# A change to a kernel

A Trainium2 kernel in Tile. Each change is traced through the code before it is run; then its result is given, and at the end why.

## The inputs

The reference program's inputs, by name, type and shape:

~~~text
x: float32 [4, 56, 56, 96]
L0_conv_norm_w: float32 [96]
L0_conv_norm_b: float32 [96]
L0_conv_in_w: float32 [384, 96]
L0_conv_out_w: float32 [96, 192]
L0_conv_ssm_dtw: float32 [4, 192, 12]
L0_conv_ssm_dtb: float32 [4, 192]
L0_conv_ssm_xw: float32 [4, 44, 192]
L0_conv_ssm_Alog: float32 [4, 192, 16]
L0_conv_ssm_D: float32 [4, 192]
L0_conv_dir_w: float32 [4]
L0_conv_norm2_w: float32 [96]
L0_conv_norm2_b: float32 [96]
L0_conv_ffn_w1: float32 [384, 96]
L0_conv_ffn_b1: float32 [384]
L0_conv_ffn_w2: float32 [96, 384]
L0_conv_ffn_b2: float32 [96]
L1_conv_dw_w: float32 [96, 1, 3, 3]
L1_conv_dw_b: float32 [96]
L1_conv_bn1_g: float32 [96]
L1_conv_bn1_b: float32 [96]
L1_conv_bn1_m: float32 [96]
L1_conv_bn1_v: float32 [96]
L1_conv_pw_w: float32 [96, 96]
L1_conv_pw_b: float32 [96]
L1_conv_bn2_g: float32 [96]
L1_conv_bn2_b: float32 [96]
L1_conv_bn2_m: float32 [96]
L1_conv_bn2_v: float32 [96]
L1_conv_ln_g: float32 [96]
L1_conv_ln_b: float32 [96]
L1_conv_in_proj_w: float32 [384, 96]
L1_conv_conv_w: float32 [192, 1, 3, 3]
L1_conv_conv_b: float32 [192]
L1_conv_x_proj_w: float32 [4, 38, 192]
L1_conv_dt_w: float32 [4, 192, 6]
L1_conv_dt_b: float32 [4, 192]
L1_conv_A_logs: float32 [768, 16]
L1_conv_Ds: float32 [768]
L1_conv_out_norm_g: float32 [192]
L1_conv_out_norm_b: float32 [192]
L1_conv_out_proj_w: float32 [96, 192]
L1_conv_fus_w: float32 [96, 192]
L1_conv_fus_b: float32 [96]
L1_conv_fus_ln_g: float32 [96]
L1_conv_fus_ln_b: float32 [96]
L2_attn_Wqkv: float32 [96, 288]
L2_attn_bqkv: float32 [288]
L2_attn_Wff: float32 [96, 96]
L2_attn_bff: float32 [96]
L2_ffn_W1: float32 [384, 96]
L2_ffn_b1: float32 [384]
L2_ffn_W2: float32 [96, 384]
L2_ffn_b2: float32 [96]
L3_attn_Wqkv: float32 [96, 288]
L3_attn_bqkv: float32 [288]
L3_attn_Wff: float32 [96, 96]
L3_attn_bff: float32 [96]
L3_ffn_W1: float32 [384, 96]
L3_ffn_b1: float32 [384]
L3_ffn_W2: float32 [96, 384]
L3_ffn_b2: float32 [96]
~~~

## The kernel

This version passes the check below. Parts that the changes do not touch are left out, as marked.

~~~python
from contextlib import ExitStack
from itertools import chain
import numpy as np
import concourse.bass as bass
import concourse.tile as tile
from concourse import mybir
from concourse._compat import with_exitstack
from concourse.masks import make_identity
F32 = mybir.dt.float32
F16 = mybir.dt.float16
BF16 = mybir.dt.bfloat16
F8 = mybir.dt.float8e5
# ... lines 13 to 16 left out
HS = 56
L = HS * HS
C = 96
DI = 192
NS = 16
NE = 2
NG = 3
NQ = 4
NT = 112
CW = 448
CR = CW // HS
NCW = L // CW
# ... lines 29 to 39 stand in the diff
    def __init__(self, rows):
        self.rows, self.parts, self.at, self.n = rows, [], {}, 0
    def add(self, name, a):
        a = np.asarray(a)
        a = a.reshape(a.shape[0], -1)
        if a.shape[0] < self.rows:
            a = np.concatenate([a, np.zeros((self.rows - a.shape[0], a.shape[1]), a.dtype)], 0)
        self.at[name] = (self.n, a.shape[1])
        self.parts.append(a)
        self.n += a.shape[1]
    def array(self):
        return np.ascontiguousarray(np.concatenate(self.parts, 1))
# ... lines 52 to 54 left out
def lay_out(i):
    i = {k: np.asarray(v) for k, v in i.items()}
    c96, c128, w96, w128, q96, q128 = Cols(C), Cols(128), Cols(C), Cols(128), Cols(C), Cols(128)
    p0, p1 = "L0_conv_", "L1_conv_"
    for n in ("norm_w", "norm_b", "norm2_w", "norm2_b", "ffn_b2"):
        c96.add("0" + n, i[p0 + n][:, None])
    for n in (
        "dw_b bn1_g bn1_b bn1_m bn1_v pw_b bn2_g bn2_b bn2_m bn2_v ln_g ln_b fus_b fus_ln_g fus_ln_b"
    ).split():
        c96.add("1" + n, i[p1 + n][:, None])
    c96.add("1dw_w", i[p1 + "dw_w"].reshape(C, 9))
    for l in "23":
        c96.add(l + "bq", i[f"L{l}_attn_bqkv"][:C, None])
        c96.add(l + "bff", i[f"L{l}_attn_bff"][:, None])
        c96.add(l + "b2", i[f"L{l}_ffn_b2"][:, None])
        c128.add(l + "b1", i[f"L{l}_ffn_b1"].reshape(3, 128).T)
# ... lines 71 to 80 left out
    wd = np.zeros((2, 4, 128, WD), np.float32)
    for l, (xw, dw, db, al, dd) in enumerate(scan):
        r = RANK[l]
        for k in range(4):
# ... lines 85 to 89 left out
            wt = np.zeros((128, C), np.float32)
            for e in range(NE):
                wt[64 * e + 32 : 64 * e + 32 + r] = dw[k].T[:, C * e : C * e + C]
            bias = np.zeros((128, NE), np.float32)
# ... lines 94 to 104 left out
    ):
        c128.add(n + "a", v[:128])
        c128.add(n + "b", v[128:])
    w96.add("0in", _in_blocks(i[p0 + "in_w"].T))
    w96.add("1in", _in_blocks(i[p1 + "in_proj_w"].T))
    w96.add("0w1", i[p0 + "ffn_w1"].T)
# ... lines 111 to 119 left out
    for l in "23":
        w96.add(l + "qkv", i[f"L{l}_attn_Wqkv"])
        w96.add(l + "ff", i[f"L{l}_attn_Wff"])
        q96.add(l + "w1", i[f"L{l}_ffn_W1"].T)
        q128.add(l + "w2", i[f"L{l}_ffn_W2"].T.reshape(3, 128, C).transpose(1, 0, 2))
    bqkv = np.stack([i[f"L{l}_attn_bqkv"] for l in "23"])
    cols = {"c96": c96, "c128": c128, "w96": w96, "w128": w128, "q96": q96, "q128": q128}
    arrays = {"x": np.ascontiguousarray(i["x"]).reshape(NB, L, C), "bqkv": bqkv, "wd": wd}
    arrays.update({k: v.array() for k, v in cols.items()})
    return arrays, {k: v.at for k, v in cols.items()}
class Net:
    def __init__(self, ctx, tc, aps, at, out):
        self.tc, self.nc, self.aps, self.at, self.out = tc, tc.nc, aps, at, out
        pool = lambda name, **kw: ctx.enter_context(tc.tile_pool(name=name, **kw))
        self.const = pool("const", bufs=1)
        self.big = pool("big", bufs=1)
        self.psum = pool("psum", bufs=1, space=bass.MemoryType.PSUM)
        self.dram = pool("dram", bufs=1, space=bass.MemoryType.DRAM)
        self.setup()
        self.dg = None
        self.U = [self.big.tile([C, L], F32, name=f"U{e}") for e in range(NE)]
        self.Y = [self.big.tile([C, L], F32, name=f"Y{e}") for e in range(NE)]
        self.sp = pool("scan", bufs=2)
        self.wp = pool("work", bufs=2)
        d = lambda name, *shape: [self.dram.tile(list(shape), F32, name=f"{name}{i}") for i in range(NB)]
# ... lines 145 to 151 stand in the diff
        a, n = self.at[group][name]
        return self.tiles[group][:, a : a + n]
    def fold(self, name, w, g=None):
        nc = self.nc
        n = w.shape[1]
        o = self.const.tile([C, n], F32, name=name)
        if g is not None:
            nc.vector.tensor_scalar_mul(o, w, g)
            w = o
        ps = self.ps()
        nc.tensor.matmul(ps[:C, :n], self.avg96, w, start=True, stop=True)
        nc.vector.tensor_tensor(o, w, ps[:C, :n], ALU.subtract)
        return o
    def fold_bias(self, name, w, b, extra=None):
        nc = self.nc
        o = self.const.tile([128, 3], F32, name=name)
        ps = self.ps()
        for m in range(3):
            nc.tensor.matmul(ps[:, m : m + 1], w[:, 128 * m : 128 * m + 128], b, start=True, stop=True)
        if extra is None:
# ... lines 172 to 175 left out
    def small(self, name, rows, cols, *terms):
        nc = self.nc
        o = self.const.tile([rows, cols], F32, name=name)
        ps = self.ps()
        for i, (a, b) in enumerate(terms):
            nc.tensor.matmul(ps[:rows, :cols], a, b, start=i == 0, stop=i == len(terms) - 1)
        nc.vector.tensor_copy(o, ps[:rows, :cols])
        return o
    def setup(self):
        nc, tc, const = self.nc, self.tc, self.const
        par = self.par
        self.tiles = {}
        for g in ("c96", "c128", "w128"):
            t = const.tile(list(self.aps[g].shape), F32, name=g)
            nc.scalar.dma_start(t, self.aps[g])
            self.tiles[g] = t
        self.qkv = const.tile([C + 1, 2, 3 * C], F32, name="qkv")
        for n in range(2):
            nc.scalar.dma_start(self.qkv[C : C + 1, n, :], self.aps["bqkv"][n : n + 1, :])
        self.ident = const.tile([128, 128], F32, name="ident")
# ... lines 196 to 204 left out
        self.avg96 = const.tile([C, C], F32, name="avg96")
        nc.vector.memset(self.avg96, 1.0 / C)
        self.cen96 = const.tile([C, C], F32, name="cen96")
        nc.vector.tensor_tensor(self.cen96, self.ident[:C, :C], self.avg96, ALU.subtract)
        self.avg192 = const.tile([128, 1], F32, name="avg192")
# ... lines 210 to 216 left out
        self.eps = {}
        for e in (1e-5, 1e-6):
            self.eps[e] = const.tile([128, 1], F32, name=f"eps{int(1e6 * e + 0.5)}")
# ... lines 220 to 239 left out
        self.cscale = const.tile([128, 4], F32, name="cscale")
        nc.vector.memset(self.cscale, 1.0)
        nc.vector.tensor_copy(self.cscale[:NS], w[:NS])
        self.skip = []
# ... lines 244 to 256 left out
        for n, bias in (("bn1", "1dw_b"), ("bn2", "1pw_b")):
# ... lines 258 to 261 left out
            nc.vector.tensor_tensor(s, s, par("c96", f"1{n}_g"), ALU.mult)
            nc.vector.tensor_tensor(t, par("c96", bias), par("c96", f"1{n}_m"), ALU.subtract)
            nc.vector.tensor_tensor(t, t, s, ALU.mult)
            nc.vector.tensor_tensor(t, t, par("c96", f"1{n}_b"), ALU.add)
            bn[n] = (s, t)
        self.bn1 = bn["bn1"]
        self.w1q = const.tile([C, 2, 3, 128], F8, name="w1q")
        self.w2q = const.tile([128, 2, 3, C], F8, name="w2q")
        self.b1q = const.tile([128, 2, 3], F32, name="b1q")
        self.b2q = const.tile([C, 2], F32, name="b2q")
        with tc.tile_pool(name="stage", bufs=1) as st:
# ... lines 273 to 278 left out
            for n, l in enumerate("23"):
                t = st.tile([128, 3], F8, name="b1s")
                nc.vector.tensor_copy(t, par("c128", l + "b1"), saturate=False)
                nc.vector.tensor_copy(self.b1q[:, n, :], t)
                t = st.tile([C, 1], F8, name="b2s")
                nc.vector.tensor_copy(t, par("c96", l + "b2"), saturate=False)
                nc.vector.tensor_copy(self.b2q[:, n : n + 1], t)
            t = st.tile(list(self.aps["w96"].shape), F32, name="w96")
            nc.scalar.dma_start(t, self.aps["w96"])
            self.tiles["w96"] = t
            c96 = lambda n: par("c96", n)
            self.in_w = [
                self.fold("in0", par("w96", "0in"), c96("0norm_w")),
                self.fold("in1", par("w96", "1in"), c96("1ln_g")),
            ]
            self.in_b = [
                self.fold_bias("inb0", par("w96", "0in"), c96("0norm_b")),
                self.fold_bias("inb1", par("w96", "1in"), c96("1ln_b")),
            ]
            self.w1 = self.fold("w1", par("w96", "0w1"), c96("0norm2_w"))
            self.b1 = self.fold_bias("b1", par("w96", "0w1"), c96("0norm2_b"), par("c128", "0b1"))
            self.wff = const.tile([C, 2, C], F32, name="wff")
            self.wqt = const.tile([C, 2, C], F32, name="wqt")
            for n, l in enumerate("23"):
                f = st.tile([C, 3 * C], F32, name="qkvf")
                w = par("w96", l + "qkv")
                ps = self.ps()
                nc.tensor.matmul(ps[:C, : 3 * C], self.avg96, w, start=True, stop=True)
                nc.vector.tensor_tensor(self.qkv[:C, n], w, ps[:C, : 3 * C], ALU.subtract)
                ps = self.ps()
                nc.tensor.transpose(ps[:C, :C], self.qkv[:C, n, :C], self.ident[:C, :C])
                nc.vector.tensor_copy(self.wqt[:, n], ps[:C, :C])
                nc.vector.tensor_copy(self.wff[:, n], par("w96", l + "ff"))
            s2, t2 = bn["bn2"]
            t = st.tile([C, C], F32, name="pws")
            nc.vector.tensor_scalar_mul(t, par("w96", "1pw"), s2)
            self.wc = self.small("wc", C, C, (t, par("w96", "1fa")))
            self.bf = self.small("bf", C, 1, (par("w96", "1fa"), t2))
            nc.vector.tensor_tensor(self.bf, self.bf, c96("1fus_b"), ALU.add)
            out = par("w96", "1out")
            self.wyg, self.wyb = [], []
            for n, s in (("a", slice(0, 128)), ("b", slice(128, DI))):
                rows = s.stop - s.start
                y = self.small("wy" + n, rows, C, (out[:, s], par("w96", "1fb")))
                for l, p in ((self.wyg, "1g"), (self.wyb, "1b")):
                    t = const.tile([rows, C], F32, name="w" + p + n)
                    nc.vector.tensor_scalar_mul(t, y, par("c128", p + n)[:rows])
                    l.append(t)
# ... lines 327 to 406 stand in the diff
        return ps
    def scans(self):
        nc, sp = self.nc, self.sp
        chunks = []
        for l in range(2):
            for i in range(NB):
                for n, (orient, rev) in enumerate(ORDER):
                    for step in range(NCS):
                        ch = Step()
                        ch.l, ch.i, ch.orient, ch.rev, ch.step = l, i, orient, rev, step
                        ch.k = 2 * orient + rev if l == 0 else orient + 2 * rev
                        ch.c = NCS - 1 - step if rev else step
# ... lines 419 to 440 stand in the diff
            b = self.spread_b(ch, q)
            v = sp.tile([128, NG, CS], F32, name="v", bufs=3)
            ahead = NQ * e + q not in OWN
            if ahead:
                nc.gpsimd.tensor_tensor(v[:, 2], ch.du[e][:, 2], ch.cb[q][:, 1], ALU.mult)
            return b, v, ahead
        nxt = begin(0)
        das = [decay(0, g) for g in range(NG)]
# ... lines 449 to 480 stand in the diff
                if g == 2 and ch.step < NCS - 1:
# ... lines 482 to 497 stand in the diff
            self.y = self.psum.tile([128, 512], F32, tag="y", name="y", bufs=1)[:, :CS]
        for n, g in enumerate((0, 1, 2, 2)):
            nc.tensor.matmul(
                self.y[32 * n : 32 * n + 32], self.four, hc[:, g], start=q == 0 or n == 3, stop=n == 3,
# ... lines 502 to 524 stand in the diff
        blocks = [slice(q * NT, (q + 1) * NT) for q in range(4)]
# ... lines 526 to 560 stand in the diff
        return t
    def diagonals(self, *weights):
        t = self.wp.tile([128, 9, 192], F32, name="dg", bufs=1)
        out, n = [], 0
        for w in weights:
            p = w.shape[0]
# ... lines 567 to 572 stand in the diff
    def conv(self, diag, win, lo, *parts):
        taps = [4, 0, 1, 2, 3, 5, 6, 7, 8]
        for n, tap in enumerate(taps):
            dy, dx = tap // 3 - 1, tap % 3 - 1
            x0, x1 = max(0, -dx), min(HS, HS - dx)
            for ps, r0, rows in parts:
                o = ps.rearrange("p (a b) -> p a b", b=HS)
                a, e = max(r0, -dy), min(r0 + rows, HS - dy)
                self.nc.tensor.matmul(
# ... lines 582 to 589 stand in the diff
        self.nc.sync.dma_start(
# ... lines 591 to 617 stand in the diff
        w2 = par("w128", "0w2").rearrange("p (m c) -> p m c", m=3)
        def part(c):
            s = slice(c * CW, (c + 1) * CW)
# ... lines 621 to 774 stand in the diff
                    return
# ... lines 776 to 809 stand in the diff
        else:
            nc.vector.tensor_tensor(self.g, self.g, ps, ALU.add)
    def attention(self, n):
        nc = self.nc
        m = C + 1
        def step(rows, *terms):
            ps = self.ps()[:rows, :C]
            nc.tensor.matmul(ps, *terms, start=True, stop=True)
# ... lines 818 to 872 stand in the diff
    shape, dtype = inputs["x"].shape, inputs["x"].dtype
    data, at = lay_out(inputs)
    nc = _bacc.Bacc("TRN2", target_bir_lowering=False, num_devices=1)
    arrays, aps = {}, {}
    for name, a in data.items():
        arrays[f"in_{name}_dram"] = a
        aps[name] = nc.dram_tensor(
            f"in_{name}_dram", a.shape, mybir.dt.from_np(a.dtype), kind="ExternalInput"
        ).ap()
    out = nc.dram_tensor("out_0_dram", (NB, L, C), mybir.dt.from_np(dtype), kind="ExternalOutput").ap()
    with tile.TileContext(nc) as tc:
        tile_net(tc, aps, at, out)
    r = _run(nc, [arrays], core_ids=[0])
    return r.results[0]["out_0_dram"].reshape(shape)
~~~

## The check

Each version is built for the chip and then run in the instruction-level simulator with its race detector on. The run must end, and the outputs must be finite and agree with the reference within bounds. A version can fail by a data race, a semaphore race, a deadlock, NaN or inf, wrong values, a read of memory that it has not written, or a refusal by the build. The simulator fills memory that was never written with NaN and refuses most reads of bytes that still belong to an earlier tile. Tile gives a tile its slot at its first write; tiles of one tag take their slots in the order in which the code first writes them, while other ready work may be reordered; a deadlock over slots is found when the kernel is built.

## Change 1, to the kernel above

~~~diff
--- before.py
+++ after.py
@@ -29,11 +29,13 @@
 CS = 448
 NCS = L // CS
 RANK = (12, 6)
-NW = 10
-NWIN = 2
-UNITS = 4 * NCS * NE * NG * NQ
-OWN = (5, 6)
-LAST = NE * NG * NQ
+NW = 13
+NWIN = 3
+OWN = (4, 5)
+FULL = 4 * NCS * NE * NQ - 13
+TURNS = (150, 150, 150, 150, 150, 220, 220, 220)
+BANKS = 2
+DEPTH = 3
 ORDER = ((0, 0), (0, 1), (1, 0), (1, 1))
 WD = NE * 128 + C + NE + NE * NQ * NG
 class Cols:
@@ -145,7 +147,7 @@
         self.xd, self.xrd = d("x", C, L), d("xr", C, L)
         self.ud, self.zd, self.yd, self.md = d("u", DI, L), d("z", DI, L), d("y", DI, L), d("m", DI, L)
     def ps(self):
-        return self.psum.tile([128, 512], F32, tag="ps", name="ps", bufs=3)
+        return self.psum.tile([128, 512], F32, tag="ps", name="ps", bufs=BANKS)
     def w(self, rows=128):
         return self.wp.tile([128, CW], F32, tag="w", name="w", bufs=NW)[:rows]
     def par(self, group, name):
@@ -327,80 +329,118 @@
     def in_order(self, a, orient, lo, n):
         a = a.rearrange("p (h w) -> p w h" if orient else "p (h w) -> p h w", w=HS)
         return a[:, lo // HS : (lo + n) // HS, :]
+    def pp(self):
+        return self.psum.tile([128, 512], F32, tag="pp", name="pp", bufs=1)[:, :CS]
     def project_step(self, ch):
+        ch.ps = self.pp()
+        for e in range(NE):
+            self.nc.tensor.matmul(
+                ch.ps.rearrange("p (a b) -> p a b", b=HS), ch.par.wx[:, e],
+                self.in_order(self.U[e], ch.orient, ch.c * CS, CS), start=e == 0, stop=e == NE - 1,
+            )
+    def parameters(self, ch):
         nc, sp = self.nc, self.sp
-        l, i, k = ch.l, ch.i, ch.k
         if ch.first:
             for n in range(4):
                 a = slice(n * L // 4, (n + 1) * L // 4)
                 for e in range(NE):
-                    nc.sync.dma_start(self.U[e][:, a], self.ud[i][C * e : C * e + C, a])
+                    nc.sync.dma_start(self.U[e][:, a], self.ud[ch.i][C * e : C * e + C, a])
         if ch.step == 0:
+            self.p = p = Step()
             wd = sp.tile([128, WD], F32, name="wd")
-            nc.sync.dma_start(wd, self.aps["wd"][l, k])
+            nc.sync.dma_start(wd, self.aps["wd"][ch.l, ch.k])
             a = NE * 128
-            self.wx = wd[:C, :a].rearrange("p (e m) -> p e m", e=NE)
-            self.wt = wd[:, a : a + C]
+            p.wx = wd[:C, :a].rearrange("p (e m) -> p e m", e=NE)
+            p.wt = wd[:, a : a + C]
             a += C
-            self.dtb = wd[:C, a : a + NE]
-            na = sp.tile([128, NE, NQ, NG], F32, name="na")
-            nc.scalar.activation(na.rearrange("p e q g -> p (e q g)"), wd[:, a + NE :], AF.Exp)
-            nc.gpsimd.tensor_scalar_mul(na, na, -1.0)
-            self.na = na
-            self.carry = sp.tile([128, NE, NQ, NG], F32, name="carry")
-        ch.na, ch.carry, ch.wt, ch.dtb = self.na, self.carry, self.wt, self.dtb
-        ps = self.ps()[:, :CS]
-        for e in range(NE):
-            nc.tensor.matmul(
-                ps.rearrange("p (a b) -> p a b", b=HS), self.wx[:, e],
-                self.in_order(self.U[e], ch.orient, ch.c * CS, CS), start=e == 0, stop=e == NE - 1,
-            )
+            p.dtb = wd[:C, a : a + NE]
+            p.alog = wd[:, a + NE :]
+            p.na = sp.tile([128, NE, NQ, NG], F32, name="na")
+            p.carry = sp.tile([128, NE, NQ, NG], F32, name="carry")
+        ch.par = self.p
+    def rows(self, ch):
+        nc, sp, p = self.nc, self.sp, ch.par
+        if ch.step == 0:
+            na = p.na.rearrange("p e q g -> p (e q g)")
+            nc.scalar.activation(na, p.alog, AF.Exp)
+            nc.vector.tensor_scalar_mul(na, na, -1.0)
         ch.cf = sp.tile([128, CS], F32, name="cf")
-        if l == 0:
-            nc.scalar.activation(ch.cf, ps, AF.Copy, scale=self.cscale[:, k : k + 1])
+        if ch.l == 0:
+            nc.scalar.activation(ch.cf, ch.ps, AF.Copy, scale=self.cscale[:, ch.k : ch.k + 1])
         else:
-            nc.scalar.copy(ch.cf, ps)
+            nc.scalar.copy(ch.cf, ch.ps)
+    def step_sizes(self, ch):
+        nc = self.nc
         ch.cd = self.dram.tile([2 * NS, CS], F32, tag="cd", name="cd", bufs=3)
         nc.sync.dma_start(ch.cd, ch.cf[: 2 * NS])
-    def step_sizes(self, ch):
-        nc, sp = self.nc, self.sp
-        r = RANK[ch.l]
-        ch.dtc, ch.dd = [], []
-        ps = [self.ps()[:C, :CS] for e in range(NE)]
+        self.step_size(ch, 0)
+    def step_size(self, ch, e):
+        rows = slice(64 * e + 32, 64 * e + 32 + RANK[ch.l])
+        ch.ps = self.pp()[:C]
+        self.nc.tensor.matmul(ch.ps, ch.par.wt[rows], ch.cf[rows], start=True, stop=True)
+    def softplus(self, ch):
         for e in range(NE):
-            rows = slice(64 * e + 32, 64 * e + 32 + r)
-            nc.tensor.matmul(ps[e], ch.wt[rows], ch.cf[rows], start=True, stop=True)
-        for e in range(NE):
-            dt = sp.tile([C, CS], F32, name="dtc")
-            nc.scalar.activation(dt, ps[e], AF.Softplus, bias=ch.dtb[:, e : e + 1])
-            d = self.dram.tile([2, C, CS], F32, tag="dd", name="dd", bufs=4)
-            nc.sync.dma_start(d[0], dt)
+            if e:
+                self.step_size(ch, e)
+            dt = self.sp.tile([C, CS], F32, name="dtc")
+            self.nc.scalar.activation(dt, ch.ps, AF.Softplus, bias=ch.par.dtb[:, e : e + 1])
             ch.dtc.append(dt)
-            ch.dd.append(d)
     def times_u(self, ch, e):
-        nc = self.nc
         du = self.sp.tile([C, CS], F32, name="duc")
-        nc.gpsimd.tensor_tensor(
+        self.nc.gpsimd.tensor_tensor(
             du.rearrange("p (a b) -> p a b", b=HS),
             ch.dtc[e].rearrange("p (a b) -> p a b", b=HS),
             self.in_order(self.U[e], ch.orient, ch.c * CS, CS),
             ALU.mult,
         )
-        nc.sync.dma_start(ch.dd[e][1], du)
-    def spread(self, ch, e):
-        for n, l in ((0, ch.dt), (1, ch.du)):
-            t = self.sp.tile([128, NG, CS], F32, name="dt" if n == 0 else "du")
-            for s in range(4):
-                self.nc.sync.dma_start(
-                    t[32 * s : 32 * s + 32], ch.dd[e][n].rearrange("(g d) t -> d g t", d=32)
-                )
-            l.append(t)
+        ch.duc.append(du)
+    def park(self, l, t):
+        d = self.dram.tile([C, CS], F32, tag="dd", name="dd", bufs=8)
+        self.nc.sync.dma_start(d, t)
+        l.append(d)
+    def spread(self, l, d, name):
+        t = self.sp.tile([128, NG, CS], F32, name=name)
+        for s in range(4):
+            self.nc.sync.dma_start(t[32 * s : 32 * s + 32], d.rearrange("(g d) t -> d g t", d=32))
+        l.append(t)
     def fetch(self, ch, q):
         t = self.sp.tile([128, 2, CS], F32, name="cb", bufs=6)
         rows = ch.cd.rearrange("(k n) t -> n k t", k=2)
         for s in range(4):
             self.nc.sync.dma_start(t[32 * s : 32 * s + 32], rows[q + 4 * s].partition_broadcast(32))
         ch.cb.append(t)
+    def prepare(self, ch, follow, r):
+        if r == 0:
+            self.spread(ch.du, ch.dud[1], "du")
+            self.spread(ch.dt, ch.dtd[1], "dt")
+            self.fetch(ch, 3)
+        if follow is None:
+            return
+        if r == 0:
+            self.rows(follow)
+        elif r == 1:
+            self.step_sizes(follow)
+        elif r == 2:
+            self.softplus(follow)
+        elif r == 3:
+            self.times_u(follow, 0)
+            for e in range(NE):
+                self.park(follow.dtd, follow.dtc[e])
+        elif r == 4:
+            self.times_u(follow, 1)
+            self.park(follow.dud, follow.duc[0])
+            self.spread(follow.dt, follow.dtd[0], "dt")
+        elif r == 5:
+            self.park(follow.dud, follow.duc[1])
+            self.spread(follow.du, follow.dud[0], "du")
+        if r > 4:
+            self.fetch(follow, r - 5)
+    def prepare_ahead(self, far, r):
+        if far is not None:
+            if r == 5:
+                self.parameters(far)
+            elif r == 7:
+                self.project_step(far)
     def spread_b(self, ch, q):
         ps = self.psum.tile([128, 512], F32, tag="b", name="b", bufs=1)[:, :CS]
         self.nc.tensor.matmul(ps, self.sel[:, q], ch.cf, start=True, stop=True)
@@ -419,22 +459,23 @@
                         ch.first = n == 0 and step == 0
                         ch.skip = n == 0
                         ch.last = n == 3 and step == NCS - 1
-                        ch.dt, ch.du, ch.cb = [], [], []
+                        for n_ in ("dt", "du", "cb", "dtc", "duc", "dtd", "dud"):
+                            setattr(ch, n_, [])
                         chunks.append(ch)
-        ch = chunks[0]
-        self.project_step(ch)
-        self.step_sizes(ch)
-        self.times_u(ch, 0)
-        self.spread(ch, 0)
-        self.times_u(ch, 1)
-        for q in range(3):
-            self.fetch(ch, q)
+        first, second = chunks[:2]
+        self.parameters(first)
+        self.project_step(first)
+        for r in range(8):
+            self.prepare(Step(), first, r) if r else self.rows(first)
+        self.parameters(second)
+        self.project_step(second)
         rounds = [(ch, e, q) for ch in chunks for e in range(NE) for q in range(NQ)]
         nexts = dict(zip(chunks, chunks[1:]))
+        afters = dict(zip(chunks, chunks[2:]))
         def decay(n, g):
             ch, e, q = rounds[n]
             da = self.psum.tile([128, 512], F32, tag="da", name="da", bufs=3)[:, :CS]
-            nc.scalar.activation(da, ch.dt[e][:, g], AF.Exp, scale=ch.na[:, e, q, g : g + 1])
+            nc.scalar.activation(da, ch.dt[e][:, g], AF.Exp, scale=ch.par.na[:, e, q, g : g + 1])
             return da
         def begin(n):
             ch, e, q = rounds[n]
@@ -449,32 +490,24 @@
         late = None
         for n, (ch, e, q) in enumerate(rounds):
             r = NQ * e + q
-            follow = nexts.get(ch)
-            if r == 0:
-                self.spread(ch, 1)
-                self.fetch(ch, 3)
-            if follow is not None:
-                if r == 3:
-                    self.project_step(follow)
-                elif r == 4:
-                    self.step_sizes(follow)
-                    self.times_u(follow, 0)
-                elif r == 5:
-                    self.spread(follow, 0)
-                    self.times_u(follow, 1)
-                if r > 4:
-                    self.fetch(follow, r - 5)
             way = slice(None, None, -1) if ch.rev else slice(None)
             end = 0 if ch.rev else CS - 1
             b, v, ahead = nxt
-            at = ch.carry[:, e, q]
+            at = ch.par.carry[:, e, q]
             for g in range(2 if ahead else 3):
                 nc.vector.tensor_tensor(v[:, g], ch.du[e][:, g], b, ALU.mult)
             more = n + 1 < len(rounds)
             if more:
                 nxt = begin(n + 1)
+            self.prepare(ch, nexts.get(ch), r)
+            yield "C", n, r
+            self.prepare_ahead(afters.get(ch), r)
+            if late is not None and late[2] == 0 and n > 1:
+                self.keep_sums(*rounds[n - 2])
             for g in range(NG):
                 da, das[g] = das[g], None
+                if g == 2:
+                    yield "F", n, r
                 nc.vector.tensor_tensor_scan(
                     v[:, g, way], da[:, way], v[:, g, way], at[:, g : g + 1] if ch.step else 0.0, ALU.mult, ALU.add
                 )
@@ -482,16 +515,14 @@
                     nc.scalar.copy(at.unsqueeze(2), v[:, :, end : end + 1])
                 if more:
                     das[g] = decay(n + 1, g)
-                if g < 2:
-                    yield ch
             hc = sp.tile([128, NG, CS], F32, name="hc")
             nc.gpsimd.tensor_tensor(hc, v, ch.cb[q][:, 0].unsqueeze(1).to_broadcast([128, NG, CS]), ALU.mult)
             if late is not None:
                 self.add_up(*late)
             late = (ch, e, q, hc)
-            yield ch
         self.add_up(*late)
-        yield None
+        self.keep_sums(ch, e, q)
+        yield "C", len(rounds), 0
     def add_up(self, ch, e, q, hc):
         nc = self.nc
         if q == 0:
@@ -502,23 +533,22 @@
             )
         if q < NQ - 1:
             return
+        o = self.y[:C].rearrange("p (a b) -> p a b", b=HS)
+        a, w = (self.U[e], self.skip[ch.l][:, e]) if ch.skip else (self.Y[e], self.ident[:C, :C])
+        nc.tensor.matmul(o, w, self.in_order(a, ch.orient, ch.c * CS, CS), start=False, stop=True)
+    def keep_sums(self, ch, e, q):
         y = self.in_order(self.Y[e], ch.orient, ch.c * CS, CS)
-        o = self.y[:C].rearrange("p (a b) -> p a b", b=HS)
-        if ch.skip:
-            u = self.in_order(self.U[e], ch.orient, ch.c * CS, CS)
-            nc.tensor.matmul(o, self.skip[ch.l][:, e], u, start=False, stop=True)
-        else:
-            nc.tensor.matmul(o, self.ident[:C, :C], y, start=False, stop=True)
-        nc.scalar.copy(y, o)
+        self.nc.scalar.copy(y, self.y[:C].rearrange("p (a b) -> p a b", b=HS))
         if ch.last:
-            nc.sync.dma_start(self.yd[ch.i][C * e : C * e + C], self.Y[e])
+            self.nc.sync.dma_start(self.yd[ch.i][C * e : C * e + C], self.Y[e])
     def factor(self, x):
-        nc = self.nc
-        xc = self.ps()
-        nc.tensor.matmul(xc[:C, :CW], self.cen96, x, start=True, stop=True)
-        sq = self.w(C)
-        nc.scalar.activation(sq, xc[:C, :CW], AF.Square)
-        return sq, xc[:C, :CW]
+        xc = self.ps()[:C, :CW]
+        self.nc.tensor.matmul(xc, self.cen96, x, start=True, stop=True)
+        return xc
+    def squares(self, xc):
+        sq = self.w(xc.shape[0])
+        self.nc.scalar.activation(sq, xc, AF.Square)
+        return sq
     def spread_factor(self, eps, *terms):
         nc = self.nc
         ps = self.ps()
@@ -526,35 +556,51 @@
         for q, b in enumerate(blocks):
             for n, (sq, avg) in enumerate(terms):
                 nc.tensor.matmul(ps[:NT, q : q + 1], sq[:, b], avg, start=n == 0, stop=n == len(terms) - 1)
-        rs = self.wp.tile([NT, 4], F32, name="rs", bufs=2)
+        yield "F0"
+        rs = self.wp.tile([NT, 4], F32, name="rs", bufs=6)
         nc.scalar.activation(rs, ps[:NT, :4], AF.Identity, bias=self.eps[eps][:NT])
         nc.gpsimd.tensor_tensor(rs, rs, self.power[:NT], ALU.pow)
+        yield "C1"
         ps = self.ps()[:C, :CW]
         for q, b in enumerate(blocks):
             nc.tensor.matmul(
                 ps[:, b], rs[:, q : q + 1].to_broadcast([NT, C]), self.ident[:NT, :NT], start=True, stop=True
             )
         return ps
+    def normed(self, eps, x, held, out=None):
+        xc = self.factor(x)
+        yield "F0"
+        sq = self.squares(xc)
+        yield "C1"
+        f = yield from self.spread_factor(eps, (sq, self.avg96[:, :1]))
+        yield f"C{held}"
+        out = self.w(C) if out is None else out
+        self.nc.vector.tensor_tensor(out, x, f, ALU.mult)
+        return out
     def project(self, l, i, xr, s):
         nc = self.nc
         b = self.in_b[l]
         d = (self.ud, self.md)[l][i]
-        tiles = []
-        for m in range(3):
-            ps = self.ps()[:, :CW]
-            nc.tensor.matmul(ps, self.in_w[l][:, 128 * m : 128 * m + 128], xr, start=True, stop=True)
-            t = self.w()
-            if m == 0:
-                nc.scalar.activation(t, ps, AF.Identity, bias=b[:, 0:1])
-                nc.sync.dma_start(d[:128, s], t)
-            elif m == 1:
-                nc.scalar.activation(t, ps, AF.Silu, bias=b[:, 1:2])
-                nc.sync.dma_start(self.zd[i][:128, s], t)
-            else:
-                nc.scalar.activation(t[64:], ps[64:], AF.Silu, bias=b[64:, 2:3])
-                nc.sync.dma_start(self.zd[i][128:, s], t[64:])
-                nc.scalar.activation(t[:64], ps[:64], AF.Identity, bias=b[:64, 2:3])
-                nc.sync.dma_start(d[128:, s], t[:64])
+        yield "C2"
+        ps = []
+        for m in (1, 2):
+            ps.append(self.ps()[:, :CW])
+            nc.tensor.matmul(ps[-1], self.in_w[l][:, 128 * m : 128 * m + 128], xr, start=True, stop=True)
+        yield "C1"
+        t = [self.w(), self.w()]
+        nc.scalar.activation(t[0], ps[0], AF.Silu, bias=b[:, 1:2])
+        nc.scalar.activation(t[1][64:], ps[1][64:], AF.Silu, bias=b[64:, 2:3])
+        nc.scalar.activation(t[1][:64], ps[1][:64], AF.Identity, bias=b[:64, 2:3])
+        p = self.ps()[:, :CW]
+        nc.tensor.matmul(p, self.in_w[l][:, :128], xr, start=True, stop=True)
+        yield "F0"
+        nc.sync.dma_start(self.zd[i][:128, s], t[0])
+        nc.sync.dma_start(self.zd[i][128:, s], t[1][64:])
+        nc.sync.dma_start(d[128:, s], t[1][:64])
+        t = self.w()
+        nc.scalar.activation(t, p, AF.Identity, bias=b[:, 0:1])
+        yield "C0"
+        nc.sync.dma_start(d[:128, s], t)
     def get(self, d, rows, s):
         t = self.w(rows)
         self.nc.sync.dma_start(t, d[:, s])
@@ -567,6 +613,7 @@
             d = t[:p, :, n : n + p]
             for tap in range(9):
                 self.nc.gpsimd.tensor_scalar_mul(d[:, tap], self.ident[:p, :p], w[:, tap : tap + 1])
+                yield "F0"
             out.append(d)
             n += p
         return out
@@ -582,8 +629,8 @@
                     o[:, a - r0 : e - r0, x0:x1], diag[:, tap], win[:, a + dy - lo : e + dy - lo, x0 + dx : x1 + dx],
                     start=n == 0, stop=n == 8,
                 )
-            if n % 3 == 2:
-                yield
+            if n % 2 and n < 8:
+                yield "C1"
     def window(self, d, rows, c):
         lo, hi = max(0, CR * c - 1), min(HS, CR * c + CR + 1)
         t = self.wp.tile([128, CR + 2, HS], F32, name="win", bufs=NWIN)[:rows]
@@ -591,27 +638,38 @@
             t[:, : hi - lo].rearrange("p a b -> p (a b)"), d[:, lo * HS : hi * HS]
         )
         return t, lo
+    def overlap(self, part, n, depth):
+        live, c = [], 0
+        while live or c < n:
+            if self.slot == "C" and c < n and len(live) < depth:
+                live.append([part(c), "C0", 0])
+                c += 1
+            for g in list(live):
+                new = int(g[1][1:])
+                if g[1][0] == self.slot and sum(h[2] for h in live) - g[2] + new <= BANKS:
+                    g[1], g[2] = next(g[0], None), new
+                    if g[1] is None:
+                        live.remove(g)
+            yield
     def load(self, i):
         nc = self.nc
         def part(c):
             s = slice(c * CW, (c + 1) * CW)
             t = self.w(NT)[:, : 4 * C].rearrange("q (t c) -> q t c", t=4)
             nc.sync.dma_start(t, self.aps["x"][i, s].rearrange("(t q) c -> q t c", q=NT))
+            yield "C0"
+            yield "C1"
             ps = self.ps()[:C, :CW]
             for q in range(4):
                 nc.tensor.transpose(ps[:, q * NT : (q + 1) * NT], t[:, q, :], self.ident[:NT, :NT])
+            yield "F0"
             x = self.w(C)
             nc.scalar.copy(x, ps)
+            yield "C1"
             nc.sync.dma_start(self.xd[i][:, s], x)
-            yield
-            sq, _ = self.factor(x)
-            yield
-            f = self.spread_factor(1e-6, (sq, self.avg96[:, :1]))
-            xr = self.w(C)
-            nc.vector.tensor_tensor(xr, x, f, ALU.mult)
-            yield
-            self.project(0, i, xr, s)
-        yield from overlap(part, NCW)
+            xr = yield from self.normed(1e-6, x, 0)
+            yield from self.project(0, i, xr, s)
+        yield from self.overlap(part, NCW, DEPTH)
     def middle(self, i):
         nc = self.nc
         par = self.par
@@ -621,154 +679,191 @@
             d, z = self.yd[i], self.zd[i]
             ya, yb, za, zb = self.get(d[:128], 128, s), self.get(d[128:], 64, s), self.get(z[:128], 128, s), self.get(z[128:], 64, s)
             x = self.get(self.xd[i], C, s)
+            yield "C0"
+            yield "C1"
             nc.vector.tensor_tensor(ya, ya, za, ALU.mult)
             nc.vector.tensor_tensor(yb, yb, zb, ALU.mult)
-            yield
             ps = self.ps()[:C, :CW]
             nc.tensor.matmul(ps, par("w128", "0outa"), ya, start=True, stop=False)
             nc.tensor.matmul(ps, par("w128", "0outb")[:64], yb, start=False, stop=True)
+            yield "C1"
             nc.vector.tensor_tensor(x, x, ps, ALU.add)
-            yield
-            sq, _ = self.factor(x)
-            yield
-            f = self.spread_factor(1e-6, (sq, self.avg96[:, :1]))
-            xr = self.w(C)
-            nc.vector.tensor_tensor(xr, x, f, ALU.mult)
-            yield
-            g = []
-            for m in range(3):
-                ps = self.ps()[:, :CW]
-                nc.tensor.matmul(ps, self.w1[:, m * 128 : (m + 1) * 128], xr, start=True, stop=True)
+            xr = yield from self.normed(1e-6, x, 1)
+            g, ps = [], [self.ps()[:, :CW]]
+            nc.tensor.matmul(ps[0], self.w1[:, :128], xr, start=True, stop=True)
+            yield "C0"
+            g.append(self.w())
+            nc.scalar.activation(g[0], ps[0], AF.Gelu, bias=self.b1[:, :1])
+            yield "C2"
+            for m in (1, 2):
+                ps.append(self.ps()[:, :CW])
+                nc.tensor.matmul(ps[m], self.w1[:, m * 128 : (m + 1) * 128], xr, start=True, stop=True)
+            yield "C0"
+            for m in (1, 2):
                 g.append(self.w())
-                nc.scalar.activation(g[m], ps, AF.Gelu, bias=self.b1[:, m : m + 1])
-            yield
+                nc.scalar.activation(g[m], ps[m], AF.Gelu, bias=self.b1[:, m : m + 1])
+            yield "C1"
             ps = self.ps()[:C, :CW]
             for m in range(3):
                 nc.tensor.matmul(ps, w2[:, m, :], g[m], start=m == 0, stop=m == 2)
+            yield "C1"
             nc.vector.scalar_tensor_tensor(x, ps, par("c96", "0ffn_b2"), x, ALU.add, ALU.add)
             nc.sync.dma_start(self.xd[i][:, s], x)
-            yield
-            sq, _ = self.factor(x)
-            yield
-            f = self.spread_factor(1e-5, (sq, self.avg96[:, :1]))
-            xr = self.w(C)
-            nc.vector.tensor_tensor(xr, x, f, ALU.mult)
-            yield
-            self.project(1, i, xr, s)
-        yield from overlap(part, NCW)
+            xr = yield from self.normed(1e-5, x, 0)
+            yield from self.project(1, i, xr, s)
+        yield from self.overlap(part, NCW, DEPTH)
         if self.dg is None:
-            self.dg = self.diagonals(par("c128", "1conv_wa"), par("c128", "1conv_wb")[:64])
+            yield from self.run(self.diagonals(par("c128", "1conv_wa"), par("c128", "1conv_wb")[:64]))
+            self.dg = self.got
         dga, dgb = self.dg
         def convolve(c):
             s = slice(c * CW, (c + 1) * CW)
             wa, lo = self.window(self.md[i][:128], 128, c)
             wb, _ = self.window(self.md[i][128:], 64, c)
+            yield "C0"
+            yield "C1"
             ps = self.ps()[:, :CW]
             yield from self.conv(dga, wa, lo, (ps, c * CR, CR))
+            yield "C1"
             t = self.w()
             nc.scalar.activation(t, ps, AF.Silu, bias=par("c128", "1conv_ba"))
-            nc.sync.dma_start(self.ud[i][:128, s], t)
             ps = self.ps()
-            t = self.w(64)
             o = [ps[64 * h : 64 * h + 64, : CW // 2] for h in range(2)]
             yield from self.conv(dgb, wb, lo, *[(o[h], c * CR + h * CR // 2, CR // 2) for h in range(2)])
+            nc.sync.dma_start(self.ud[i][:128, s], t)
+            yield "C0"
+            t = self.w(64)
             for h in range(2):
                 nc.scalar.activation(
                     t[:, h * CW // 2 : (h + 1) * CW // 2], o[h], AF.Silu, bias=par("c128", "1conv_bb")[:64]
                 )
+            yield "C0"
             nc.sync.dma_start(self.ud[i][128:, s], t)
-        yield from overlap(convolve, NCW, 1)
+        yield from self.overlap(convolve, NCW, 2)
+    def run(self, part):
+        def whole(_):
+            yield "C1"
+            self.got = yield from part
+        yield from self.overlap(whole, 1, 1)
     def tail(self, i):
         nc = self.nc
         par = self.par
         if len(self.dg) > 1:
-            self.dg = self.diagonals(par("c96", "1dw_w"))
+            yield from self.run(self.diagonals(par("c96", "1dw_w")))
+            self.dg = self.got
         (dgx,) = self.dg
         def part(c):
             s = slice(c * CW, (c + 1) * CW)
             d, z = self.yd[i], self.zd[i]
-            ya, yb, za, zb = self.get(d[:128], 128, s), self.get(d[128:], 64, s), self.get(z[:128], 128, s), self.get(z[128:], 64, s)
-            pa, pb = self.ps()[:, :CW], self.ps()[:64, :CW]
+            za, zb = self.get(z[:128], 128, s), self.get(z[128:], 64, s)
+            win, lo = self.window(self.xd[i], C, c)
+            yield "C0"
+            yield "C1"
+            ps = self.ps()[:C, :CW]
+            yield from self.conv(dgx, win, lo, (ps, c * CR, CR))
+            ya, yb = self.get(d[:128], 128, s), self.get(d[128:], 64, s)
+            yield "F0"
+            fo = self.w(C)
+            nc.scalar.activation(fo, ps, AF.Relu, bias=self.bn1[1], scale=self.bn1[0])
+            yield "C1"
+            ps = self.ps()[:C, :CW]
+            nc.tensor.matmul(ps, self.wc, fo, start=True, stop=False)
+            nc.tensor.matmul(ps, self.wyb[0], za, start=False, stop=False)
+            nc.tensor.matmul(ps, self.wyb[1], zb, start=False, stop=True)
+            yield "F0"
+            nc.scalar.activation(fo, ps, AF.Identity, bias=self.bf)
+            yield "C1"
+            pa = self.ps()[:, :CW]
             nc.tensor.matmul(pa, self.cen192, ya, start=True, stop=False)
             nc.tensor.matmul(pa, self.neg192[:64], yb, start=False, stop=True)
+            yield "F1"
+            sa = self.squares(pa)
+            yield "C1"
+            nc.vector.tensor_tensor(za, za, pa, ALU.mult)
+            pb = self.ps()[:64, :CW]
             nc.tensor.matmul(pb, self.neg192[:, :64], ya, start=True, stop=False)
             nc.tensor.matmul(pb, self.cen192[:64, :64], yb, start=False, stop=True)
-            nc.scalar.activation(ya, pa, AF.Square)
+            yield "F1"
             nc.scalar.activation(yb, pb, AF.Square)
-            aa, ab = self.w(), self.w(64)
-            nc.vector.tensor_tensor(aa, za, pa, ALU.mult)
-            nc.vector.tensor_tensor(ab, zb, pb, ALU.mult)
-            yield
-            f = self.spread_factor(1e-5, (ya, self.avg192), (yb, self.avg192[:64]))
+            yield "C1"
+            nc.vector.tensor_tensor(zb, zb, pb, ALU.mult)
+            f = yield from self.spread_factor(1e-5, (sa, self.avg192), (yb, self.avg192[:64]))
+            yield "F0"
             rs = self.w(C)
             nc.scalar.copy(rs, f)
+            yield "C1"
             ps = self.ps()[:C, :CW]
-            nc.tensor.matmul(ps, self.wyg[0], aa, start=True, stop=False)
-            nc.tensor.matmul(ps, self.wyg[1], ab, start=False, stop=True)
-            fo = self.w(C)
-            nc.vector.tensor_tensor(fo, rs, ps, ALU.mult)
-            yield
-            win, lo = self.window(self.xd[i], C, c)
-            ps = self.ps()[:C, :CW]
-            yield from self.conv(dgx, win, lo, (ps, c * CR, CR))
-            co = self.w(C)
-            nc.scalar.activation(co, ps, AF.Relu, bias=self.bn1[1], scale=self.bn1[0])
-            ps = self.ps()[:C, :CW]
-            nc.tensor.matmul(ps, self.wc, co, start=True, stop=False)
-            nc.tensor.matmul(ps, self.wyb[0], za, start=False, stop=False)
-            nc.tensor.matmul(ps, self.wyb[1], zb, start=False, stop=True)
-            nc.vector.scalar_tensor_tensor(fo, ps, self.bf, fo, ALU.add, ALU.add)
-            yield
-            sq, xc = self.factor(fo)
+            nc.tensor.matmul(ps, self.wyg[0], za, start=True, stop=False)
+            nc.tensor.matmul(ps, self.wyg[1], zb, start=False, stop=True)
+            yield "C1"
+            nc.vector.tensor_tensor(rs, rs, ps, ALU.mult)
+            nc.vector.tensor_tensor(fo, fo, rs, ALU.add)
+            xc = self.factor(fo)
+            yield "F0"
+            sq = self.squares(xc)
             nc.scalar.activation(fo, xc, AF.Copy, scale=par("c96", "1fus_ln_g"))
-            yield
-            f = self.spread_factor(1e-5, (sq, self.avg96[:, :1]))
+            yield "C1"
+            f = yield from self.spread_factor(1e-5, (sq, self.avg96[:, :1]))
+            yield "C1"
             nc.vector.tensor_tensor(fo, fo, f, ALU.mult)
             x = self.w(C)
             r = c * CR - lo
             nc.vector.scalar_tensor_tensor(
                 x, fo, par("c96", "1fus_ln_b"), win[:, r : r + CR].rearrange("p a b -> p (a b)"), ALU.add, ALU.add
             )
-            yield
             nc.sync.dma_start(self.md[i][:C, s], x)
             yield from self.gram(0, i, c, x, s)
-        yield from overlap(part, NCW)
+        yield from self.overlap(part, NCW, DEPTH)
         for n in range(2):
-            wq, bq = self.attention(n)
-            yield
+            yield from self.run(self.attention(n))
+            wq, bq = self.got
             def ffn(c):
                 s = slice(c * CW, (c + 1) * CW)
                 d = self.md[i][:C]
                 x, xr = self.get(d, C, s), self.get(self.xrd[i], C, s)
+                yield "C0"
+                yield "C1"
                 ps = self.ps()[:C, :CW]
                 nc.tensor.matmul(ps, wq, xr, start=True, stop=True)
+                yield "C1"
                 nc.vector.scalar_tensor_tensor(x, ps, bq, x, ALU.add, ALU.add)
-                yield
-                sq, xc = self.factor(x)
+                xc = self.factor(x)
+                yield "F0"
+                sq = self.squares(xc)
                 xs = self.w(C)
                 nc.scalar.copy(xs, xc)
-                yield
-                f = self.spread_factor(1e-5, (sq, self.avg96[:, :1]))
-                xq = self.wp.tile([C, CW], F8, name="xq", bufs=1)
+                yield "C1"
+                f = yield from self.spread_factor(1e-5, (sq, self.avg96[:, :1]))
+                yield "C1"
+                xq = self.wp.tile([C, CW], F8, name="xq", bufs=DEPTH)
                 nc.vector.tensor_tensor(xq, xs, f, ALU.mult, saturate=False)
-                yield
-                hq = self.wp.tile([128, 3, CW], F8, name="hq", bufs=1)
+                h = self.wp.tile([128, 3, CW], F16, name="h", bufs=2)
+                ps = self.ps()[:, :CW]
+                nc.tensor.matmul(ps, self.w1q[:, n, 0, :], xq, start=True, stop=True)
+                yield "F0"
+                nc.scalar.copy(h[:, 0], ps)
+                yield "C2"
+                ps = []
+                for m in (1, 2):
+                    ps.append(self.ps()[:, :CW])
+                    nc.tensor.matmul(ps[-1], self.w1q[:, n, m, :], xq, start=True, stop=True)
+                yield "F0"
+                for m in (1, 2):
+                    nc.scalar.copy(h[:, m], ps[m - 1])
+                yield "C1"
+                hq = self.wp.tile([128, 3, CW], F8, name="hq", bufs=2)
                 for m in range(3):
-                    ps = self.ps()[:, :CW]
-                    nc.tensor.matmul(ps, self.w1q[:, n, m, :], xq, start=True, stop=True)
-                    h = self.wp.tile([128, CW], F16, name="h", bufs=1)
-                    nc.scalar.copy(h, ps)
-                    nc.vector.tensor_scalar(h, h, self.b1q[:, n, m : m + 1], 0.0, ALU.add, ALU.max)
-                    nc.vector.tensor_copy(hq[:, m], h, saturate=False)
-                yield
+                    nc.vector.tensor_scalar(h[:, m], h[:, m], self.b1q[:, n, m : m + 1], 0.0, ALU.add, ALU.max)
+                nc.vector.tensor_copy(hq, h, saturate=False)
                 ps = self.ps()[:C, :CW]
                 for m in range(3):
                     nc.tensor.matmul(ps, self.w2q[:, n, m, :], hq[:, m], start=m == 0, stop=m == 2)
-                y = self.wp.tile([128, CW], F16, name="h", bufs=1)[:C]
+                yield "F0"
+                y = self.wp.tile([C, CW], F16, name="yq", bufs=2)
                 nc.scalar.copy(y, ps)
+                yield "C1"
                 nc.vector.tensor_scalar(y, y, self.b2q[:, n : n + 1], None, ALU.add)
                 nc.vector.tensor_tensor(x, x, y, ALU.add)
-                yield
                 if n == 0:
                     nc.sync.dma_start(d[:, s], x)
                     yield from self.gram(1, i, c, x, s)
@@ -776,34 +871,34 @@
                 ps = self.ps()
                 for q in range(4):
                     nc.tensor.transpose(ps[:NT, q * C : (q + 1) * C], x[:, q * NT : (q + 1) * NT], self.ident[:C, :C])
+                yield "F0"
                 o = self.w()
                 nc.scalar.copy(o[:NT, : 4 * C], ps[:NT, : 4 * C])
+                yield "C0"
                 nc.sync.dma_start(
                     self.out[i, s].rearrange("(t q) c -> q t c", q=NT),
                     o[:NT, : 4 * C].rearrange("q (t c) -> q t c", t=4),
                 )
-            yield from overlap(ffn, NCW)
+            yield from self.overlap(ffn, NCW, DEPTH)
     def gram(self, n, i, c, x, s):
         nc = self.nc
-        sq, _ = self.factor(x)
-        yield
-        f = self.spread_factor(1e-5, (sq, self.avg96[:, :1]))
-        xr = self.wp.tile([C + 1, CW], F32, name="xra", bufs=1)
-        nc.gpsimd.memset(xr[C : C + 1], 1.0)
-        nc.vector.tensor_tensor(xr[:C], x, f, ALU.mult)
+        xr = self.wp.tile([C + 1, CW], F32, name="xra", bufs=DEPTH)
+        nc.vector.memset(xr[C : C + 1], 1.0)
+        yield from self.normed(1e-5, x, 1, xr[:C])
         nc.sync.dma_start(self.xrd[i][:, s], xr[:C])
-        yield
         m = C + 1
         ps = self.ps()
         for q in range(4):
             nc.tensor.transpose(ps[:NT, q * m : (q + 1) * m], xr[:, q * NT : (q + 1) * NT], self.ident[:m, :m])
+        yield "F0"
         t = self.w()
         nc.scalar.copy(t[:NT, : 4 * m], ps[:NT, : 4 * m])
-        yield
+        yield "C1"
         ps = self.ps()[:m, :m]
         for q in range(4):
             a = t[:NT, q * m : (q + 1) * m]
             nc.tensor.matmul(ps, a, a, start=q == 0, stop=q == 3)
+        yield "C0"
         if c == 0:
             self.g = self.wp.tile([m, m], F32, name="gram", bufs=2)
             nc.vector.tensor_copy(self.g, ps)
@@ -818,55 +913,59 @@
             o = self.wp.tile([m, C], F32, tag="at", name="at", bufs=2)[:rows]
             return ps, o
         ps, gv = step(m, self.g, self.qkv[:, n, 2 * C :])
+        yield "C1"
         nc.vector.tensor_copy(gv, ps)
         ps, kv = step(C, gv, self.qkv[:, n, C : 2 * C])
+        yield "C1"
         nc.vector.tensor_tensor(kv, ps, self.mask.rearrange("p a b -> p (a b)"), ALU.mult)
         ps, p = step(C, kv, self.wff[:, n])
+        yield "C1"
         nc.vector.tensor_copy(p, ps)
         l = "23"[n]
         ps = self.ps()[:C, :1]
         nc.tensor.matmul(ps, p, self.par("c96", l + "bq"), start=True, stop=True)
+        yield "C1"
         bq = self.wp.tile([C, 1], F32, name="bq", bufs=2)
         nc.vector.tensor_tensor(bq, ps, self.par("c96", l + "bff"), ALU.add)
         ps, _ = step(C, self.wqt[:, n], p)
+        yield "C0"
         wq = self.wp.tile([C, C], F32, name="wq", bufs=2)
         nc.vector.tensor_copy(wq, ps)
         return wq, bq
 class Step:
     pass
-def overlap(part, n, depth=2):
-    live, done, c = [], object(), 0
-    while live or c < n:
-        if c < n and len(live) < depth:
-            live.append(part(c))
-            c += 1
-        for g in list(live):
-            if next(g, done) is done:
-                live.remove(g)
-            yield
 @with_exitstack
 def tile_net(ctx: ExitStack, tc: tile.TileContext, aps, at, out):
     net = Net(ctx, tc, aps, at, out)
-    for _ in net.load(0):
-        pass
+    def alone(stage):
+        net.slot = "C"
+        for _ in stage:
+            net.slot = "CF"[net.slot == "C"]
+    alone(net.load(0))
     beside = [
         [net.load(1), net.load(2), net.load(3)], [net.middle(0)], [net.middle(1)], [net.middle(2)], [net.middle(3)],
         [net.tail(0)], [net.tail(1)], [net.tail(2)],
     ]
-    lengths = [120] + 4 * [125] + 3 * [275]
-    rest = iter(())
-    for n, ch in enumerate(net.scans()):
-        p, u = divmod(n, UNITS)
-        if u == 1 and p < len(beside):
-            rest, taken = chain(*beside[p]), 0
-        if u >= 1:
-            due = lengths[min(p, 7)] * u // (UNITS - LAST)
-            if u >= UNITS - LAST:
-                due = 10**6
-            while taken < due and next(rest, rest) is not rest:
+    rounds = 4 * NCS * NE * NQ
+    E = mybir.EngineType
+    with tc.manual_schedule(engines={E.PE, E.Activation, E.DVE, E.Pool}):
+        rest = iter(())
+        for slot, n, r in net.scans():
+            p, u = divmod(n, rounds)
+            net.slot = slot
+            if slot == "C" and u == 2 and p < 8:
+                rest, taken = chain(*beside[p]), 0
+            if u < 2 or p == 8:
+                continue
+            if slot == "F":
+                next(rest, None)
+            elif (r != 2 or p > 4) and taken * FULL <= TURNS[p] * u:
                 taken += 1
-    for _ in net.tail(3):
-        pass
+                next(rest, None)
+            if u == FULL and slot == "F":
+                for _ in rest:
+                    net.slot = "CF"[net.slot == "C"]
+    alone(net.tail(3))
 def kernel(**inputs):
     import concourse.bacc as _bacc
     from concourse.bass_utils import run_bass_kernel_spmd as _run
~~~

### Trace

1. The hunks, in order.
- Constants: `NW` 10→13, `NWIN` 2→3, `BANKS = 2`, `DEPTH = 3`, `FULL`, `TURNS`.
- `ps`: 3→2 PSUM slots. New `pp` tag with one slot.
- Scan preparation is cut into `parameters`, `project_step`, `rows`, `step_sizes`, `softplus`, `park`, `spread`; tag `dd` goes 4→8.
- `scans`: projection runs two chunks ahead, with yields C and F.
- `add_up` is split; `keep_sums` copies `y` later.
- Norm, project, conv and the stage parts get labels (slot letter, bank count). New `overlap` and `run`.
- `w`, `win`, `xq`, `h`, `hq`, `yq`, `xra`, `rs` depths change. One memset moves from Pool to DVE.
- Driver: four engines under `manual_schedule`.

2. PSUM: ps 2 + pp 1 + b 1 + da 3 + y 1 = 8 banks of 2 KiB. The Trainium skill's PSUM page gives 8. It fits exactly.

3. With the four engines in written order, a slot wait closes if the old tile's last reader is written earlier. Does `pp` satisfy this? `project_step(far)` writes it at r=7; `rows` reads it at r=0 of the next chunk. `step_sizes` rewrites it at r=1. `softplus` at r=2 reads e=0, then `step_size(ch, 1)` writes and is read. It is then free until r=7. In the prologue, `project_step(second)` comes after the first chunk's r=2 work, and `rows(second)` follows at n=0. Closed.

4. `y`, one slot: round n-2 with q=3 is added at the end of iteration n-1. At iteration n `late[2] == 0`, so `keep_sums(*rounds[n - 2])` reads `y` before `add_up` of round n-1 allocates the next. At n=1 `n > 1` is false; at the end `self.keep_sums(ch, e, q)` closes the last. Good.

5. The other scan tags.
- `dt`: `follow.dt[0]` at r=4; the last decay from `ch.dt[0]` is issued at r=2.
- `du`: `follow.du[0]` at r=5; `ch.du[0]` is last read at r=3. The e=1 pair at r=0 replaces tiles finished by r=7.
- `cf`: two, the old one last read by `spread_b` at r=6.
- `dd`: four per chunk, in the DRAM pool. `cb`: at most five live against six.
- `da` is scanned before `decay(n + 1, g)`; `b` is read before `begin(n + 1)`.
- `hc`: two live.

All close. Begin at r=7 needs the follower's `cf`, `du[0]`, `cb[0]`, written at r=0, 5, 5. `carry` and `na` get slots at first write and are not read before it.

6. Is `U` overwritten too early? `parameters(far)` with `far.first` runs at r=5 of chunk 26 of 28. The last chunk projected at r=7 of chunk 25, and its `times_u` calls run at r=3 and r=4 of chunk 26. Directions with `ch.skip` false do not read `U` in `add_up`. Closed by `elif r == 4: self.times_u(follow, 1)`.

7. Is `ud` written before that load? One phase is 4·7·2·4 = 224 rounds, so `FULL` = 211. The stage is drained at u=211 slot F; the load is at u=26·8+5 = 213. The last `yd` copy of phase p is in iteration u=1 of p+1 and the new stage starts at u=2. Phase 8 has only its u=0 yield and hits `continue`. Sound.

8. Labels against banks. `overlap` allows a segment if the other parts' holdings plus its own stay ≤ 2. Load: C1 transpose, F0 copy, C1 factor, F0, C1, F0, C1, then C0 multiply, C2 two projections, C1 reads both and then allocates one, F0. Middle: `normed(..., 1)` reads `f` before `ps[0]` is allocated; C2 is entered holding 0. Tail: `F1` keeps `pa`, and C1 multiplies by `pa` before `pb` is allocated. Gram and attention read the old bank first. No segment holds more than its label, and every C2 waiter holds zero, so drains progress.

9. Could `h`, two slots for three parts, lock? By hand for ffn: part 0 copies `h` at F7 and waits for C2; part 1 copies at F8; part 2 gets a bank at C8, advances at C9, drops to 0 at F9. Part 0 takes C2 at C10 and frees `h` at C11. Part 2 copies its `h` only at F13, making two live. Part 1 goes at C17; part 3 starts at C18 and copies at F24, with only part 2's tile live. The n=1 variant runs C14, C18 similarly. Closed by list order giving the oldest part first claim.

10. `win`: convolve has two parts with two windows each, four against three slots. The fourth, `wb` of part 1, is a sync-queue DMA, outside the manual engines. It waits for `wa` of part 0, whose PE taps precede part 1's `dgb` taps. No cycle.

11. `w`, 13 slots. Middle start: 5 tiles per part; in the call that starts part 2, part 0 first frees four, leaving 1+5+5 = 11. Tail peak is six per part (za, zb, ya, yb, fo, sa). Parts 0 and 1 are staggered, 6+5, and part 2 is bank-starved with two: 13. Later phases hold fewer. Exactly enough on this count.

12. Does c==0 create `self.g` first? Part 0 is served first in every pass and all parts have equal label sequences, so it is not overtaken. `dg` is rewritten only in `tail(0)`, after `middle(3)` is drained.

13. Operands: each DVE instruction has at most one PSUM input; Pool touches only SBUF; the memset starts at partition 96. `za` feeds `wyb[0]` before being multiplied by `pa`, and `fo` sums the same three terms as before. Values hold.

14. SBUF bytes per partition. U and Y 50176. Scan: v 16128, cb 21504, dt/du/hc 32256, cf/dtc/duc 10752, wd/na/carry 3456 = 84096. Work: w 23296, win 6720, xq 1344, h 5376, hq 2688, yq 1792, xra 5376, dg 6912, small about 2624 = 56128. Sum 190400, against about 208 KiB: about 22,400 remain for `const`. Named constants (qkv 2304, in0/in1 3072, w1 1536, wff/wqt 1536, w1q/w2q 1344, masks, identities, folded weights) estimate to about 21 to 22 KB. Several of those lines are left out, so the total cannot be formed exactly; it is tight and not shown to overflow.

15. Weighing: no order cycle, early read or illegal operand was found. The riskiest new access is the early `U` load from `ud`, closed by the drain at `u == FULL and slot == "F"`, two rounds before it. Residual risks are SBUF space, then a slot cycle in `w`. The forecast is a pass.

Verdict before the run: it passes the check (chance of passing: 76 in 100).

### Result

The version passed the check. It also gave the right result on a Trainium2 chip.

## Why change 1 passed

A near version produced NaN or inf:

~~~text
NonfiniteError: y0_278 has 14336 nan elements, 25%
~~~

From that version to this one:

~~~diff
--- before.py
+++ after.py
@@ -954,7 +954,7 @@
             p, u = divmod(n, rounds)
             net.slot = slot
-            if slot == "C" and u == 1 and p < 8:
+            if slot == "C" and u == 2 and p < 8:
                 rest, taken = chain(*beside[p]), 0
-            if u < 1 or p == 8:
+            if u < 2 or p == 8:
                 continue
             if slot == "F":
~~~

The easiest place to break is the handover of `yd` between phases. `keep_sums` runs two rounds late. The last sums of phase p are therefore stored in iteration u=1 of phase p+1, and that comes after the iteration's `yield "C", n, r`. Only there does `self.nc.sync.dma_start(self.yd[ch.i][C * e : C * e + C], self.Y[e])` write the e=1 rows, 96 to 191.

`if slot == "C" and u == 2 and p < 8:` starts the stage one round later, so `middle` and `tail` issue their `yd` reads after that write.

The near version started at u=1. Its `next(rest, None)` ran `self.get(d[:128], 128, s)` at the u=1 C yield, before the store had been written in program order. Tile can order a read only after writes already traced. The first such read is in `middle(0)`.

The numbers fit. The slice that is read into `ya`, `d[:128, s]`, is 128 by 448 = 57344 elements. Its rows 96 to 127 are 32 by 448 = 14336, exactly 25%. The e=0 rows had already been stored, in iteration u=221. The message names `y0_278`: `self.yd` is made by `d("y", DI, L)` with `name=f"{name}{i}"`, so `y0` is the DRAM tile `self.yd[0]`, the source of that read. That the suffix `_278` is only a counter is likely, not printed. The rule comes from the code's order together with the checker's NaN fill of unwritten memory.

The trace in hindsight. The forecast was right. Step 7 decided it: "The last `yd` copy of phase p is in iteration u=1 of p+1 and the new stage starts at u=2". The near run confirms this. Step 15 ranked the `U` load from `ud` as riskiest; it is closed too (drain at 211, load at 213), but the margin the near run exposed is the `yd` one.



Step 14 rested partly on left-out constants, and the pass settles that they fit. Step 11's count of 13 `w` tiles and step 9's hand schedule for `h` were estimates that did not replay every driver turn. The pass settles that no slot cycle arises, but not those exact counts.

To carry over. When a store is deferred by some rounds and other work is interleaved at yields, compare the exact yield at which the consumer's first read is issued with the place in the same iteration where the last deferred store is written.
